# A change to a kernel

A Trainium2 kernel in raw Bass. Each change is traced through the code before it is run; then its result is given, and at the end why.

## The inputs

The reference program's inputs, by name, type and shape:

~~~text
x: float32 [12500, 32]
src: int32 [200000]
dst: int32 [200000]
edge_attr3_2x32: float32 [200000, 2, 32]
L0_gnn_W_l_in: float32 [64, 32]
L0_gnn_b_l_in: float32 [64]
L0_gnn_W_r_in: float32 [64, 32]
L0_gnn_W_l_out: float32 [32, 64]
L0_gnn_b_l_out: float32 [32]
L0_gnn_W_r_out: float32 [32, 64]
L1_gnn_W1: float32 [32, 32]
L1_gnn_b1: float32 [32]
L1_gnn_W2s: float32 [32, 64]
L1_gnn_b2s: float32 [64]
L1_gnn_W2d: float32 [32, 64]
L1_gnn_b2d: float32 [64]
L1_gnn_attn: float32 [1, 2, 32]
~~~

## The kernel

This version passes the check below. Parts that the changes do not touch are left out, as marked.

~~~python
import concourse.bass as bass
from concourse import mybir
from concourse.alu_op_type import AluOpType as ALU
from contextlib import ExitStack
F32 = mybir.dt.float32
I32 = mybir.dt.int32
BF16 = mybir.dt.bfloat16
F16 = mybir.dt.float16
ACT = mybir.ActivationFunctionType
AX = mybir.AxisListType
DVE_ENGINE = [mybir.EngineType.DVE]
SP_ENGINE = [mybir.EngineType.SP]
P = 128
HEAD = 4
K = 4
GROUP = P * K
WINDOW = 128
SLOTS = 4
SG = 2
ST = SG * K
IG = SLOTS * SG
F = 32
HID = 64
H = 2
ROW = HID + H
PART = 7
BEFORE = 3
SROWS = 64
BIG = 1.0e38
EPS = 1e-5
SLOPE = 0.2
SCRATCH = 16432
CLAMPED = "set-up clamps the starts"
NOWHERE = 1 << 20
CLASSES = ((2, 64, 64), (3, 84, 42), (4, 64, 32), (5, 72, 24), (6, 63, 21), (7, 72, 18), (8, 80, 16), (9, 84, 14),
           (10, 96, 12), (11, 66, 11), (12, 50, 10), (13, 99, 9), (14, 18, 9), (14, 48, 8), (15, 64, 8))
FIRST_TILES = 912
HEAD_TILES = sum(tiles for _, tiles, _ in CLASSES)
WIDEST = max(span for span, _, _ in CLASSES)
ALL_HIGHS = 100
BANK = 512
# ... lines 42 to 47 stand in the diff
    tile = 0
    for span, tiles, per_block in CLASSES:
        yield span, slice(tile, tile + tiles), pieces_of(span)
        tile += tiles
def piece_range(pieces):
    own = [tiles for _, tiles, n in class_ranges() if n == pieces]
    return slice(own[0].start, own[-1].stop)
class Head:
    def __init__(self):
        self.blocks, self.units, self.items = [], [], []
        tile = 0
        for span, tiles, per_block in CLASSES:
            pieces = pieces_of(span)
            size = span * ALL_HIGHS // pieces
            for _ in range(tiles // per_block):
                block, first = len(self.blocks), len(self.units)
# ... lines 64 to 68 left out
                    self.items.append({"tiles": list(range(t, t + step)), "span": span, "first": len(self.units),
                                       "last": len(self.units) + len(banks) // 2 - 1})
# ... lines 71 to 80 left out
        self.read, self.blocks = read, head.blocks[:blocks]
# ... lines 82 to 106 left out
        self.steps = len(self.weight) + 8
# ... lines 108 to 112 left out
        whole, at, adds, n, done = sum(self.weight), {}, {}, 0, 0
# ... lines 114 to 125 left out
    rows = groups // K
# ... lines 127 to 132 left out
class Link:
    def __init__(self, engine, sem):
        self.engine, self.sem, self.count, self.base = engine, sem, 0, 0
    def __call__(self, instruction):
        instruction.then_inc(self.sem, 1)
        self.count += 1
        self.engine.wait_ge(self.sem, self.base + self.count)
    def iteration(self, i, per_iteration, before):
        self.base, self.count = i * per_iteration + before, 0
    def after(self, total):
        self.base, self.count = 0, total
def wide(ap, at, shape):
    return ap.unsqueeze(at).to_broadcast(shape)
def build(nc, x, src, dst, edge_attr, wl_in, bl_in, wr_in, wl_out, bl_out, wr_out,
          w1, b1, w2s, b2s, w2d, b2d, attn, out):
    N, E = x.shape[0], src.shape[0]
    IT, G, J, NCH = sizes(N, E)
    LONG = K * GROUP
    NK = NCH * K
    assert NK == ALL_HIGHS
    FULLJ, RESTJ = E // LONG, E % LONG
# ... lines 154 to 164 left out
    with ExitStack() as whole:
        def sb(name, shape, dt=F32, ctx=whole):
            return ctx.enter_context(nc.sbuf_tensor(name, shape, dt))
        by_slot = {stage: [whole.enter_context(nc.semaphore(f"{stage}_gathered{s}")) for s in range(SLOTS)]
# ... lines 169 to 172 left out
        def new_sem(ctx, name):
            sem = ctx.enter_context(nc.semaphore(name))
            spent.append(sem.num)
            return sem
# ... lines 177 to 182 left out
        ident = sb("ident", [P, P])
        iota = sb("iota", [P, WINDOW])
        unit_col = sb("unit_col", [P, 1])
        pid = sb("pid", [P, 1])
        ones = sb("ones", [1, P])
        attn_sb = sb("attn_sb", [P, HID])
        w_in_t = sb("w_in_t", [4 * F, HID])
# ... lines 190 to 192 left out
        w_out_t = sb("w_out_t", [HID, F])
        w_node = sb("w_node", [F + 1, 2 * ROW + F])
        w1_twice = sb("w1_twice", [HID, F])
        table_a = sb("table_a", [P, NCH * GROUP])
        scratch = sb("scratch", [P, SCRATCH])
        nodes = sb("nodes", [P, NCH, K, F])
        rest = sb("rest", [P, NCH, K, F])
        src_idx = sb("src_idx", [P, G + IG, K], I32)
        dst_rel = sb("dst_rel", [P, G + SG, K])
        e_tab = sb("e_tab", [P, BEFORE + G + SROWS, K, H])
        win = sb("win", [1, G], I32)
        head = Head()
        HB, T1 = len(head.blocks), HEAD_TILES
        JH = -(-T1 // 16)
        assert T1 % ST == 0 and NK * 5 <= 512
        HT = JH * 16
# ... lines 209 to 212 left out
        at = COUNTS
        head_key, at = scratch[:, at:at + HT], at + HT
        head_low, at = scratch[:, at:at + HT], at + HT
        count_up, at = scratch[:, at:at + WIDEST * NK // 2].bitcast(F16), at + WIDEST * NK // 2
        sums, at = scratch[:, at:at + 2 * F].rearrange("p (w f) -> p w f", w=2), at + 2 * F
        places, at = scratch[:, at:at + 2 * WINDOW].rearrange("p (w q) -> p w q", w=2), at + 2 * WINDOW
        lows, at = scratch[:, at:at + RING * P].bitcast(BF16).rearrange("p (i w q) -> p i w q", i=RING, w=2), at + RING * P
        assert at <= SCRATCH
        flat_rest = rest[:, :, :, :].rearrange("p c k f -> p (c k) f")
        general = sb("general", [1, 1], I32)
        attn_whole = sb("attn_whole", [P, HID])
        gath = sb("gath", [P, SLOTS, ST, ROW])
        idx_buf = sb("idx_buf", [P, SLOTS, ST], I32)
        onehot = sb("onehot", [P, 2, ST, WINDOW])
        flat_nodes = nodes[:, :, :, :].rearrange("p c k f -> p (c k) f")
        BIG_W = 2 * F + 2 * ROW
        w_big, add_big = (nodes[:, :, :, :].rearrange("p c k f -> p (c k f)")[:, i * BIG_W:(i + 1) * BIG_W]
                          for i in range(2))
        with ExitStack() as ctx:
# ... lines 232 to 238 stand in the diff
            win_f = sb("win_f", [1, G], F32, ctx)
# ... lines 240 to 256 stand in the diff
            ps_b = ctx.enter_context(nc.psum_tensor("ps_b", [P, 512], F32))
# ... lines 258 to 264 stand in the diff
                                  .rearrange("p (c q) -> p c q", q=P)
# ... lines 266 to 272 stand in the diff
            count_i = flat_rest[:, :, :].rearrange("p a f -> p (a f)")[:, 0:WIDEST * NK].bitcast(I32)
            head_win_f = sb("head_win_f", [1, HB], F32, ctx)
            within = sb("within", [P, len(CLASSES)], F32, ctx)
            column_i = sb("column_i", [P, HB], I32, ctx)
# ... lines 277 to 296 stand in the diff
            turned_used = new_sem(ctx, "turned_used")
            w_turned = new_sem(ctx, "w_turned")
            after_loaded, copies_stored, cols_made, bad_ready, bad_turned = (
                new_sem(ctx, n) for n in ("after_loaded", "copies_stored", "cols_made",
                                                             "bad_ready", "bad_turned"))
            win_ready = new_sem(ctx, "win_ready")
            win_spread = new_sem(ctx, "win_spread")
            block = ctx.enter_context(nc.Block())
            @block.gpsimd
            def _(pool):
                pool.iota(iota_i[:, :], [[1, P]], base=0, channel_multiplier=0).then_inc(iotas, 1)
# ... lines 308 to 335 stand in the diff
                             allow_slow_non_contiguous=True).then_inc(after_loaded, 16)
                sp.wait_ge(pads_set, 2)
                full = N // GROUP
                sp.dma_start(nodes[:, 0:full, :, :].rearrange("p c k f -> p c (k f)"),
                             x[0:full * GROUP, :].rearrange("(c p k) f -> p c (k f)", p=P, k=K)).then_inc(x_loaded, 16)
# ... lines 341 to 347 stand in the diff
                sp.wait_ge(around_set, 2)
                at = BEFORE * GROUP
                sp.dma_start(dst_dram[0:at].rearrange("(p q) -> p q", p=P), lead[:, :]).then_inc(copies_stored, 16)
                sp.dma_start(dst_dram[at:at + J * LONG].rearrange("(j q) -> j q", q=LONG), rows_i[0:J, :])\
                  .then_inc(copies_stored, 16)
                sp.dma_start(dst_dram[at + J * LONG:].rearrange("(p q) -> p q", p=P), trail[:, :])\
                  .then_inc(copies_stored, 16)
                sp.wait_ge(copies_stored, 80)
                sp.wait_ge(src_loaded, 48)
                sp.wait_ge(dst_loaded, 48)
                sp.wait_ge(after_loaded, 16)
# ... lines 359 to 364 stand in the diff
                act.dma_start(wr_back[:, :], wr_out).then_inc(w_loaded, 16)
# ... lines 366 to 372 stand in the diff
                act.dma_start(w_node[F:F + 1, 0:HID], b2s.rearrange("(a f) -> a f", a=1)).then_inc(w_loaded, 16)
                act.dma_start(w_node[F:F + 1, ROW:ROW + HID], b2d.rearrange("(a f) -> a f", a=1)).then_inc(w_loaded, 16)
# ... lines 375 to 423 stand in the diff
                                       ALU.logical_shift_left))
# ... lines 425 to 447 stand in the diff
                    starts = start_row[:, tile:tile + tiles]
                    dve.tensor_scalar(limit_row[:, tile:tile + tiles], starts, float(span), None, ALU.add)
                    placed = dve.tensor_scalar(head_win_f[:, b:b + blocks], starts[:, ::per_block], float(N), None,
                                               ALU.min)
                    tile, b = tile + tiles, b + blocks
                link(placed)
                tile, b = 0, 0
# ... lines 455 to 485 stand in the diff
                    blocks = tiles // per_block
                    columns = head_rel[0:per_block * span, b:b + blocks]
                    dve.scalar_tensor_tensor(columns, ps_w[0:per_block * span, 3, b:b + blocks],
                                             within[0:per_block * span, i:i + 1],
# ... lines 490 to 520 stand in the diff
                ends_of_parts = range(PART * IG, min(G, -(-E // GROUP) + 2), PART * IG)
                if ends_of_parts:
                    a, b = ends_of_parts[0], ends_of_parts[-1] + 1
# ... lines 524 to 569 stand in the diff
                b = 0
                for i, (span, tiles, per_block) in enumerate(CLASSES):
                    pe.matmul(ps_w[0:per_block * span, 3, b:b + tiles // per_block],
# ... lines 573 to 578 stand in the diff
                pe.wait_ge(w_loaded, 15 * 16)
                for part in range(4):
# ... lines 581 to 590 stand in the diff
            n0, slots = done // ST, IT * SLOTS - done // ST
            taken, adds = plan.tiles(slots)
            read = plan.read
            lent = sum(1 for step in range(QUARTERS * read) for i, t in taken.get(step, ()) if t == 0)
            def kept_before(b):
                return head.blocks[b]["end"] - plan.first_unit
            with ExitStack() as ctx:
                counts = scratch[:, 0:COUNTS].bitcast(BF16).rearrange("p (w a q) -> p w a q", w=2, a=NK)
                ring = e_tab[:, :, :, :].rearrange("p g k h -> p (g k h)").bitcast(BF16)
# ... lines 600 to 602 left out
                ps_s = ctx.enter_context(nc.psum_tensor(f"{tag}_ps_s", [P, 512], F32))
                sem = lambda n: new_sem(ctx, f"{tag}_{n}")
# ... lines 605 to 611 left out
                opened, padded, cells_made, counted, kept, cut, less, multiplied, summed_up, windowed, \
                    head_added, onehot_ready, summed, tail_added, turned, placed, quarter_used, distant, lent_ready = map(sem, (
                        "opened", "padded", "cells_made", "counted", "kept", "cut", "less", "multiplied",
                        "summed_up", "windowed", "head_added", "onehot_ready", "summed", "tail_added", "turned", "placed",
                        "quarter_used", "distant", "lent_ready"))
                stored = [sem(f"stored{w}") for w in range(2)]
                loaded = [sem(f"loaded{q}") for q in range(2 * QUARTERS)]
# ... lines 619 to 625 stand in the diff
                        pool.sem_inc(opened, 1)
                        for t in range(ST):
                            g, k = (n0 + i) * SG + t // K, t % K
                            pool.indirect_dma_start(
                                out=gath[:, s, t, 0:F], out_offset=None, in_=table_dram,
                                in_offset=bass.IndirectOffsetOnAxis(ap=src_idx[:, g, k:k + 1], axis=0),
                            ).then_inc(gathered[s], 16)
                @block.sync
                def _(sp):
# ... lines 635 to 638 left out
                    for w in range(2 if store else 0):
                        sp.wait_ge(stored[w], (len(plan.blocks) + 1 - w) // 2 * 16)
# ... lines 641 to 651 left out
                def _(act):
                    for i in range(lent):
                        if i >= 2:
                            act.wait_ge(summed, i - 1)
                        for t in range(ST):
                            g, k = (n0 + i) * SG + t // K, t % K
                            far = act.activation(onehot[:, i % 2, t, :], iota[:, :], ACT.Square,
                                                 bias=dst_rel[:, g, k:k + 1], scale=-1.0)
                        far.then_inc(distant, 1)
                        act.wait_ge(distant, i + 1)
                        act.activation(onehot[:, i % 2, :, :], onehot[:, i % 2, :, :], ACT.Relu,
                                       bias=unit_col[:, 0:1], scale=-2.0).then_inc(lent_ready, 1)
                    if values is not None:
                        act.activation(parts[:, :, 0:F], values, ACT.Copy).then_inc(cut, 1)
                    for u, unit in enumerate(head.units[plan.first_unit:plan.end_unit]):
                        b, q, d = unit["block"], unit["size"], unit["span"]
                        if values is not None and u in (4, 8):
                            act.wait_ge(less, u // 4)
                            part = u // 4
                            act.activation(parts[:, :, part * F:(part + 1) * F], carry, ACT.Copy).then_inc(cut, 1)
                        c, odd = divmod(u - TURN, 2)
                        if values is not None and 0 <= c < NCH and not odd:
                            act.wait_ge(turned, c + 1)
                            act.activation(table_a[3 * F:4 * F, c * GROUP:(c + 1) * GROUP]
                                           .rearrange("f (p k) -> f k p", k=K),
                                           ps_s[3 * F:4 * F, :].rearrange("f (k p) -> f k p", k=K), ACT.Copy)\
                               .then_inc(placed, 1)
# ... lines 679 to 691 left out
                        act.activation(to, ps_c[u % 3][:, :, 0:q].rearrange("p h (d a) -> p h a d", d=d),
                                       ACT.Copy).then_inc(kept, 1)
                @block.tensor
                def _(pe):
                    for step in range(plan.steps):
# ... lines 697 to 710 left out
                        if values is not None and 0 <= c < NCH and not odd:
                            if c:
                                pe.wait_ge(placed, c)
# ... lines 714 to 769 left out
                        for i, tile in enumerate(item["tiles"]):
# ... lines 771 to 843 left out
        def general_sum(tag, rows, table, slots, fill, cleared):
            with ExitStack() as ctx:
                rel = sb(f"{tag}_rel", [P, ST], F32, ctx)
                ps = ctx.enter_context(nc.psum_tensor(f"{tag}_ps", [rows, WINDOW], F32))
# ... lines 848 to 1125 left out
        with ExitStack() as ctx:
# ... lines 1127 to 1139 left out
            SPAN = 5
# ... lines 1141 to 1235 left out
        with ExitStack() as ctx:
# ... lines 1237 to 1240 left out
            ps = [ctx.enter_context(nc.psum_tensor(f"ps_n{i}", [P, K, 256], F32)) for i in range(4)]
            sem = lambda n: new_sem(ctx, f"n1_{n}")
            (pads_set, rows_loaded, places_made, places_stored, projected, squared, var_ready, sqrt_done, rec_done,
             taken) = map(sem, ("pads_set", "rows_loaded", "places_made", "places_stored", "projected", "squared",
                                "var_ready", "sqrt_done", "rec_done", "taken"))
# ... lines 1246 to 1369 left out
            bias = sb("bias", [P, SLOTS, ST * H], F32, ctx)
# ... lines 1371 to 1381 left out
            ps_s = ctx.enter_context(nc.psum_tensor("ps_s", [P, K, P], F32))
# ... lines 1383 to 1848 left out
        with ExitStack() as ctx:
            SPAN = 5
# ... lines 1851 to 1855 left out
            ps = [ctx.enter_context(nc.psum_tensor(f"ps_out{g}", [P, 512], F32)) for g in range(8)]
# ... lines 1857 to 1877 left out
            def _(dve):
                link = Link(dve, link_sem)
                def centre(g, rows):
                    v, m = flat_rest[:, rows, :], mean[:, rows]
                    dve.wait_ge(projected, g + 1)
                    for half, lo, hi in ((0, 0, 16), (1, 16, SPAN * K)):
                        part = flat_rest[:, rows.start + lo:rows.start + hi, :]
                        added = dve.tensor_tensor(part, part, ps[g % 4 * 2 + half][:, 0:(hi - lo) * F]
# ... lines 1886 to 1933 left out
~~~

## The check

Each version is built for the chip and then run in the instruction-level simulator with its race detector on. The run must end, and the outputs must be finite and agree with the reference within bounds. A version can fail by a data race, a semaphore race, a deadlock, NaN or inf, wrong values, a read of memory that it has not written, or a refusal by the build. The simulator fills memory that was never written with NaN and refuses most reads of bytes that still belong to an earlier tile. The race detector takes semaphore waits and drains, with what follows from them, as order. Queue order serves between TensorE's matmuls and transposes, except in the row-tile case below; on another engine it does not order a compute instruction's write after an earlier compute instruction's read, whatever the distance. It also counts as data races, when nothing orders them, two engines on one PSUM bank and 32-partition quadrant, reads included; two matmuls from different row tiles of one tiling mode into one bank and quadrant; and two Pool instructions in which different Q7 cores both read or both write the same 16 partitions, the cores being counted from each operand's start partition. A wait on an engine's compute instruction covers its earlier compute instructions. Most reads of SBUF or PSUM bytes last written under another tensor's name are refused, padding included.

## Change 1, to the kernel above

~~~diff
--- before.py
+++ after.py
@@ -42,6 +42,7 @@
 RING = 4
 LEAD = 2
 QUARTERS = 4
+EARLY = SLOTS
 def pieces_of(span):
     return next(n for n in (1, 2, 4) if span * ALL_HIGHS // n <= BANK)
 def class_ranges():
@@ -232,7 +233,8 @@
             rows_i = scratch[:, 0:LONG].bitcast(I32)
             rows_f = scratch[:, LONG:3 * LONG].rearrange("p (w q) -> p w q", w=2)
             src_rows = onehot[:, :, :, :].rearrange("p a b c -> p (a b c)").bitcast(I32)
-            even = FULLJ // 16 * 16
+            even, last = FULLJ // 16 * 16, min(96, FULLJ // 32 * 32)
+            assert even <= last
             iota_i = sb("iota_i", [P, P], I32, ctx)
             pid_i = sb("pid_i", [P, 1], I32, ctx)
             dst_col = sb("dst_col", [P, G, K], F32, ctx)
@@ -240,17 +242,19 @@
             w_rows = sb("w_rows", [HID, 3, HID], F32, ctx)
             lead = sb("lead", [P, BEFORE * GROUP // P], I32, ctx)
             trail = sb("trail", [P, (SROWS + 1) * GROUP // P], I32, ctx)
-            linear = sb("linear", [F + 1, HID], F32, ctx)
+            linear = sb("linear", [F + 1, 2, HID], F32, ctx)
             around_set = new_sem(ctx, "around_set")
             after_i = sb("after_i", [P, 1], I32, ctx)
             after_f = sb("after_f", [P, 1], F32, ctx)
             mark = sb("mark", [1, 1], F32, ctx)
-            lowest = sb("lowest", [P, 1], F32, ctx)
-            bad = sb("bad", [P, 5], F32, ctx)
+            worst = sb("worst", [P, 1], F32, ctx)
+            bad = sb("bad", [P, 8], F32, ctx)
+            zero_col = sb("zero_col", [P, 1], F32, ctx)
+            beyond = sb("beyond", [P, 1], F32, ctx)
             steps = scratch[:, 3 * LONG:4 * LONG]
             steps_end = 4 * LONG
             assert 2 * HT >= G * K
-            reach = scratch[:, steps_end:steps_end + G * K]
+            seen = [scratch[:, at:at + G * K].rearrange("p (g k) -> p g k", k=K) for at in (steps_end, LONG)]
             bad_row = sb("bad_row", [1, P], F32, ctx)
             ps_t = ctx.enter_context(nc.psum_tensor("ps_t", [P, 16, P], F32))
             ps_w = ctx.enter_context(nc.psum_tensor("ps_w", [P, 4, 128], F32))
@@ -258,7 +262,8 @@
             ps_s = ctx.enter_context(nc.psum_tensor("ps_starts", [P, 2, 512], F32))
             CLASS_COLUMNS = len(CLASSES) * P
             assert CLASS_COLUMNS <= 2 * ST * WINDOW
-            start_row, limit_row = (sb(n, [1, HT], F32, ctx) for n in ("start_row", "limit_row"))
+            limit_row = sb("limit_row", [1, HT], F32, ctx)
+            start_row = e_tab[0:1, :, :, :].rearrange("p g k h -> p (g k h)")[:, CLASS_COLUMNS:CLASS_COLUMNS + HT]
             within_f = onehot[0:1, :, :, :].rearrange("p a b c -> p (a b c)")[:, 0:CLASS_COLUMNS]\
                 .rearrange("p (c q) -> p c q", q=P)
             within_i, spread_i = (table_a[0:rows, at:at + CLASS_COLUMNS].bitcast(I32)
@@ -266,7 +271,7 @@
                                   for rows, at in ((1, 0), (64, CLASS_COLUMNS)))
             assert steps_end + 3 * HT <= COUNTS
             low_i, high_i, dst_v = (scratch[:, steps_end + i * HT:steps_end + (i + 1) * HT] for i in range(3))
-            quarter = low_i
+            quarter, offset = low_i, high_i
             low_i, high_i = low_i.bitcast(I32), high_i.bitcast(I32)
             of_rest = flat_rest[:, :, :].rearrange("p a f -> p (a f)")
             src_v = of_rest[:, WIDEST * NK:WIDEST * NK + HT].bitcast(I32)
@@ -277,20 +282,23 @@
             column_f = sb("column_f", [P, HB], F32, ctx)
             spread_f = e_tab[0:64, :, :, :].rearrange("p g k h -> p (g k h)")[:, 0:CLASS_COLUMNS]\
                 .rearrange("p (c q) -> p c q", q=P)
-            within_made, columns_loaded, head_turned, head_used, starts_ready, starts_spread, limits_ready, \
+            within_made, columns_loaded, starts_ready, starts_spread, limits_ready, \
                 limits_spread, within_ready, head_placed, head_spread, limits_used = (
                     new_sem(ctx, n) for n in (
-                        "within_made", "columns_loaded", "head_turned", "head_used", "starts_ready", "starts_spread",
+                        "within_made", "columns_loaded", "starts_ready", "starts_spread",
                         "limits_ready", "limits_spread", "within_ready", "head_placed", "head_spread",
                         "limits_used"))
             pads_set = new_sem(ctx, "pads_set")
+            src_pads, dst_pads, zeroed, steps_made, rel_made, offset_made, checked = (
+                new_sem(ctx, n) for n in ("src_pads", "dst_pads", "zeroed", "steps_made", "rel_made", "offset_made",
+                                          "checked"))
+            full_groups, rest_rows = E // GROUP, E % GROUP // K
+            CHECKS = 4 + 2 * bool(rest_rows)
             src_loaded = new_sem(ctx, "src_loaded")
             dst_loaded = new_sem(ctx, "dst_loaded")
             x_loaded = new_sem(ctx, "x_loaded")
             w_loaded = new_sem(ctx, "w_loaded")
             iotas = new_sem(ctx, "iotas")
-            consts = new_sem(ctx, "consts")
-            src_used = new_sem(ctx, "src_used")
             link_sem = new_sem(ctx, "setup_link")
             rows_ready = new_sem(ctx, "rows_ready")
             turned = new_sem(ctx, "turned")
@@ -308,28 +316,35 @@
                 pool.iota(pid_i[:, :], [[0, 1]], base=0, channel_multiplier=1).then_inc(iotas, 1)
                 pool.memset(nodes[:, N // GROUP:NCH, :, :], 0.0).then_inc(pads_set, 1)
                 pool.memset(w_node[:, :], 0.0).then_inc(pads_set, 1)
+                pool.memset(column_i[:, :], 0).then_inc(pads_set, 1)
                 pool.memset(lead[:, :], -1).then_inc(around_set, 1)
                 pool.memset(trail[:, :], NOWHERE).then_inc(around_set, 1)
-                pool.memset(table_a[0:3 * F, 2 * CLASS_COLUMNS:], 0.0)
-                pool.memset(column_i[:, :], 0).then_inc(pads_set, 1)
+                pool.memset(within_i[:, :, :], 0).then_inc(within_made, 1)
                 pool.iota(count_i, [[1, WIDEST * NK]], base=0, channel_multiplier=0).then_inc(within_made, 1)
-                pool.memset(spread_i, 1).then_inc(within_made, 1)
-                pool.memset(within_i[:, :, :], 0).then_inc(within_made, 1)
                 pool.wait_ge(within_made, 3)
                 for i, (span, _, per_block) in enumerate(CLASSES):
                     pool.iota(spread_i[:, i, 0:per_block * span].rearrange("p (t d) -> p t d", d=span),
                               [[1, per_block], [0, span]], base=0, channel_multiplier=-1).then_inc(within_made, 1)
                     pool.iota(within_i[:, i, 0:per_block * span].rearrange("a (t d) -> a t d", d=span),
                               [[0, per_block], [1, span]], base=0, channel_multiplier=0).then_inc(within_made, 1)
-                pool.wait_ge(within_ready, 1)
-                pool.memset(table_a[0:3 * F, 0:2 * CLASS_COLUMNS], 0.0)
+                pool.wait_ge(turned_used, 2)
+                for i in range(EARLY):
+                    for t in range(ST):
+                        g, k = (FIRST_TILES // ST + i) * SG + t // K, t % K
+                        pool.indirect_dma_start(
+                            out=gath[:, i, t, 0:F], out_offset=None, in_=x,
+                            in_offset=bass.IndirectOffsetOnAxis(ap=src_idx[:, g, k:k + 1], axis=0),
+                        ).then_inc(by_slot["sum_x"][i], 16)
             @block.sync
             def _(sp):
-                sp.wait_ge(consts, 1)
-                for rows, values, landed in ((rows_i, dst, dst_loaded), (src_rows, src, src_loaded)):
-                    for lo, hi in ((0, even), (even, FULLJ)):
-                        sp.dma_start(rows[lo:hi, :], values[lo * LONG:hi * LONG].rearrange("(j q) -> j q", q=LONG))\
-                          .then_inc(landed, 16)
+                loads = ((src_rows, src, src_loaded, src_pads), (rows_i, dst, dst_loaded, dst_pads))
+                for rows, values, landed, _ in loads:
+                    sp.dma_start(rows[0:even, :], values[0:even * LONG].rearrange("(j q) -> j q", q=LONG))\
+                      .then_inc(landed, 16)
+                for rows, values, landed, pads in loads:
+                    sp.wait_ge(pads, 1)
+                    sp.dma_start(rows[even:FULLJ, :], values[even * LONG:FULLJ * LONG].rearrange("(j q) -> j q", q=LONG))\
+                      .then_inc(landed, 16)
                     sp.dma_start(rows[FULLJ:FULLJ + 1, 0:RESTJ],
                                  values[FULLJ * LONG:E].rearrange("(j q) -> j q", q=RESTJ)).then_inc(landed, 16)
                 sp.dma_start(after_i[0:FULLJ, :], dst[LONG:E:LONG].rearrange("(j a) -> j a", a=1),
@@ -341,7 +356,7 @@
                 left = (N - full * GROUP) // K
                 sp.dma_start(nodes[0:left, full, :, :].rearrange("p k f -> p (k f)"),
                              x[full * GROUP:N, :].rearrange("(p k) f -> p (k f)", k=K)).then_inc(x_loaded, 16)
-                sp.wait_ge(rows_ready, 1)
+                sp.wait_ge(rows_ready, 2)
                 sp.dma_start(drow_dram, rows_f[0:J, 1, :]).then_inc(copies_stored, 16)
                 sp.wait_ge(cols_made, 1)
                 sp.dma_start(dcol_dram, dst_col[:, :, :].rearrange("p g k -> p (g k)")).then_inc(copies_stored, 16)
@@ -359,6 +374,14 @@
                 sp.wait_ge(x_loaded, 32)
             @block.scalar
             def _(act):
+                tile, b = 0, 0
+                act.wait_ge(pads_set, 3)
+                for span, tiles, per_block in CLASSES:
+                    blocks = tiles // per_block
+                    act.dma_start(column_i[0:per_block, b:b + blocks],
+                                  dst[tile * P:(tile + tiles) * P:P].rearrange("(b t) -> t b", b=blocks),
+                                  allow_slow_non_contiguous=True).then_inc(columns_loaded, 16)
+                    tile, b = tile + tiles, b + blocks
                 act.dma_start(w_rows[0:HID, 0, 0:F], wl_in).then_inc(w_loaded, 16)
                 act.dma_start(w_rows[0:HID, 1, 0:F], wr_in).then_inc(w_loaded, 16)
                 act.dma_start(w_rows[0:F, 2, :], wl_out).then_inc(w_loaded, 16)
@@ -366,7 +389,6 @@
                 act.dma_start(b_in[:, :], bl_in.rearrange("(f a) -> f a", a=1)).then_inc(w_loaded, 16)
                 act.dma_start(b_out[3 * F:4 * F, :], bl_out.rearrange("(f a) -> f a", a=1)).then_inc(w_loaded, 16)
                 act.dma_start(attn_sb[:, :], attn.rearrange("a h f -> a (h f)").to_broadcast([P, HID])).then_inc(w_loaded, 16)
-                act.wait_ge(pads_set, 2)
                 act.dma_start(w_node[0:F, 0:HID], w2s).then_inc(w_loaded, 16)
                 act.dma_start(w_node[0:F, ROW:ROW + HID], w2d).then_inc(w_loaded, 16)
                 act.dma_start(w_node[0:F, 2 * ROW:2 * ROW + F], w1).then_inc(w_loaded, 16)
@@ -375,49 +397,74 @@
                 act.dma_start(w_node[F:F + 1, 2 * ROW:2 * ROW + F], b1.rearrange("(a f) -> a f", a=1)).then_inc(w_loaded, 16)
                 act.dma_start(w1_twice[0:F, :], w1).then_inc(w_loaded, 16)
                 act.dma_start(w1_twice[F:HID, :], w1).then_inc(w_loaded, 16)
-                tile, b = 0, 0
-                act.wait_ge(pads_set, 3)
-                for span, tiles, per_block in CLASSES:
-                    blocks = tiles // per_block
-                    act.dma_start(column_i[0:per_block, b:b + blocks],
-                                  dst[tile * P:(tile + tiles) * P:P].rearrange("(b t) -> t b", b=blocks),
-                                  allow_slow_non_contiguous=True).then_inc(columns_loaded, 16)
-                    tile, b = tile + tiles, b + blocks
+                act.wait_ge(rows_ready, 1)
+                nothing = zero_col[0:3 * F, 0:1]
+                act.activation(table_a[0:3 * F, 2 * CLASS_COLUMNS:],
+                               nothing.to_broadcast([3 * F, NCH * GROUP - 2 * CLASS_COLUMNS]), ACT.Copy)\
+                   .then_inc(zeroed, 1)
+                act.wait_ge(within_ready, 1)
+                act.activation(table_a[0:3 * F, 0:2 * CLASS_COLUMNS], nothing.to_broadcast([3 * F, 2 * CLASS_COLUMNS]),
+                               ACT.Copy).then_inc(zeroed, 1)
+                act.wait_ge(steps_made, 1)
+                act.activation(steps[0:J, :], steps[0:J, :], ACT.Relu, scale=-1.0, accum_out=bad[0:J, 0:1])\
+                   .then_inc(checked, 1)
+                act.wait_ge(rel_made, 1)
+                act.activation(seen[0][:, 0:full_groups, :], dst_rel[:, 0:full_groups, :], ACT.Relu, scale=-1.0,
+                               accum_out=bad[:, 1:2]).then_inc(checked, 1)
+                act.activation(seen[1][:, 0:full_groups, :], dst_rel[:, 0:full_groups, :], ACT.Relu,
+                               bias=beyond[:, 0:1], accum_out=bad[:, 2:3]).then_inc(checked, 1)
+                if rest_rows:
+                    partial = dst_rel[0:rest_rows, full_groups, :]
+                    act.activation(seen[0][0:rest_rows, full_groups, :], partial, ACT.Relu, scale=-1.0,
+                                   accum_out=bad[0:rest_rows, 5:6]).then_inc(checked, 1)
+                    act.activation(seen[1][0:rest_rows, full_groups, :], partial, ACT.Relu,
+                                   bias=beyond[0:rest_rows, 0:1], accum_out=bad[0:rest_rows, 6:7]).then_inc(checked, 1)
+                act.wait_ge(offset_made, 1)
+                act.activation(dst_v[:, 0:T1], dst_v[:, 0:T1], ACT.Relu, bias=unit_col[:, 0:1], accum_out=bad[:, 4:5])\
+                   .then_inc(checked, 1)
                 act.wait_ge(w_loaded, 15 * 16)
                 act.wait_ge(columns_loaded, len(CLASSES) * 16)
             @block.vector
             def _(dve):
                 link = Link(dve, link_sem)
-                last = min(96, FULLJ // 32 * 32)
-                link(dve.memset(src_rows[last:P, :], 0))
-                link(dve.memset(rows_i[last:P, :], NOWHERE))
+                dve.memset(src_rows[last:J, RESTJ:LONG], 0).then_inc(src_pads, 1)
+                dve.memset(rows_i[last:J, RESTJ:LONG], NOWHERE).then_inc(dst_pads, 1)
                 link(dve.memset(after_i[:, :], NOWHERE))
-                dve.memset(ones[:, :], 1.0).then_inc(consts, 1)
+                dve.memset(ones[:, :], 1.0)
+                dve.memset(unit_col[:, :], 1.0)
+                dve.memset(zero_col[:, :], 0.0)
+                dve.memset(beyond[:, :], 1.0 - WINDOW)
+                dve.memset(bad[:, :], 0.0)
+                dve.memset(src_idx[:, G:G + IG, :], 0)
+                dve.memset(dst_rel[:, G:G + SG, :], float(NOWHERE))
                 dve.wait_ge(iotas, 2)
-                dve.tensor_copy(iota[:, :], iota_i[:, 0:WINDOW])
-                dve.memset(unit_col[:, :], 1.0)
                 link(dve.tensor_copy(pid[:, :], pid_i[:, :]))
                 link(dve.tensor_scalar(ident[:, :], iota_i[:, :], pid[:, 0:1], None, ALU.is_equal))
-                dve.memset(bad[:, :], 0.0)
+                dve.tensor_copy(iota[:, :], iota_i[:, 0:WINDOW])
+                dve.memset(spread_i, 1).then_inc(within_made, 1)
+                dve.wait_ge(src_loaded, 48)
+                dve.tensor_copy(rows_f[0:J, 0, :], src_rows[0:J, :]).then_inc(rows_ready, 1)
                 dve.wait_ge(dst_loaded, 48)
-                link(dve.tensor_copy(rows_f[0:J, 1, :], rows_i[0:J, :]))
-                dve.wait_ge(src_loaded, 48)
-                link(dve.tensor_copy(rows_f[0:J, 0, :], src_rows[0:J, :]))
-                dve.memset(ones[:, :], 1.0).then_inc(rows_ready, 1)
-                dve.wait_ge(turned, 1)
-                dve.tensor_copy(src_idx[:, 0:G, :].rearrange("p (j c) k -> p j (c k)", c=K),
-                                ps_t[:, :, 0:J].rearrange("p a j -> p j a")).then_inc(turned_used, 1)
-                dve.memset(src_idx[:, G:G + IG, :], 0)
-                dve.wait_ge(turned, 2)
-                link(dve.tensor_copy(dst_col[:, :, :].rearrange("p (j c) k -> p j (c k)", c=K),
-                                     ps_t[:, :, 0:J].rearrange("p a j -> p j a")))
+                dve.tensor_copy(rows_f[0:J, 1, :], rows_i[0:J, :]).then_inc(rows_ready, 1)
+                def turned_half(to, v, count):
+                    half = v % 2
+                    dve.wait_ge(turned, v + 1)
+                    return dve.tensor_copy(to[:, :, half * 8:(half + 1) * 8],
+                                           ps_t[:, half * 8:(half + 1) * 8, 0:count].rearrange("p a j -> p j a"))\
+                        .then_inc(turned_used, 1)
+                by_row = lambda ap: ap[:, 0:G, :].rearrange("p (j c) k -> p j (c k)", c=K)
+                for v in (0, 1):
+                    turned_half(by_row(src_idx), v, J)
+                for v in (2, 3):
+                    turned_half(by_row(dst_col), v, J)
+                dve.wait_ge(turned_used, 4)
                 link(dve.tensor_scalar(win_f[:, :], dst_col[0:1, :, 0], float(N), None, ALU.min))
                 dve.tensor_copy(win[:, :], win_f[:, :]).then_inc(win_ready, 1)
                 dve.memset(mark[:, :], 1.0).then_inc(cols_made, 1)
-                dve.wait_ge(head_turned, 1)
-                dve.tensor_copy(src_v[:, :].rearrange("p (j c) -> p j c", c=16),
-                                ps_t[:, :, 0:JH].rearrange("p a j -> p j a")).then_inc(head_used, 1)
-                dve.wait_ge(head_used, 1)
+                by_tile = lambda ap: ap[:, :].rearrange("p (j c) -> p j c", c=16)
+                for v in (4, 5):
+                    turned_half(by_tile(src_v), v, JH)
+                dve.wait_ge(turned_used, 6)
                 link(dve.tensor_scalar(low_i[:, :], src_v[:, :], 2, P - 1, ALU.logical_shift_right, ALU.bitwise_and))
                 dve.tensor_copy(head_low[:, :], low_i[:, :])
                 link(dve.tensor_scalar(high_i[:, :], src_v[:, :], 9, 2, ALU.logical_shift_right,
@@ -425,23 +472,15 @@
                 link(dve.tensor_scalar(src_v[:, :], src_v[:, :], K - 1, None, ALU.bitwise_and))
                 link(dve.tensor_tensor(src_v[:, :], high_i[:, :], src_v[:, :], ALU.add))
                 link(dve.tensor_copy(head_key[:, :], src_v[:, :]))
-                for pieces in (2, 4):
-                    own = piece_range(pieces)
-                    link(dve.tensor_scalar(quarter[:, own], head_key[:, own], float(NK // pieces), None, ALU.is_ge))
-                    for i in range(2, pieces):
-                        link(dve.scalar_tensor_tensor(quarter[:, own], head_key[:, own], float(NK // pieces * i),
-                                                      quarter[:, own], ALU.is_ge, ALU.add))
-                for span, own, pieces in class_ranges():
-                    if pieces > 1:
-                        keyed = dve.scalar_tensor_tensor(head_key[:, own], quarter[:, own],
-                                                         float(NK // pieces * (span - 1)), head_key[:, own],
-                                                         ALU.mult, ALU.add)
-                link(keyed)
-                dve.wait_ge(head_turned, 2)
-                link(dve.tensor_copy(dst_v[:, :].rearrange("p (j c) -> p j c", c=16),
-                                     ps_t[:, :, 0:JH].rearrange("p a j -> p j a")))
+                for v in (6, 7):
+                    turned_half(by_tile(dst_v), v, JH)
+                dve.wait_ge(turned_used, 8)
                 dve.tensor_copy(start_row[:, :], dst_v[0:1, :]).then_inc(starts_ready, 1)
-                dve.wait_ge(starts_ready, 1)
+                dve.wait_ge(within_made, 3 + 2 * len(CLASSES))
+                dve.tensor_scalar(spread_f, spread_i, 0, None, ALU.is_equal)
+                dve.wait_ge(columns_loaded, len(CLASSES) * 16)
+                dve.tensor_copy(column_f[:, :], column_i[:, :])
+                dve.tensor_copy(within_f[:, :, :], within_i[:, :, :]).then_inc(within_ready, 1)
                 tile, b = 0, 0
                 for span, tiles, per_block in CLASSES:
                     blocks = tiles // per_block
@@ -455,31 +494,46 @@
                 for span, tiles, per_block in CLASSES:
                     blocks = tiles // per_block
                     limits = limit_row[:, tile:tile + tiles].rearrange("a (b t) -> a b t", b=blocks)
-                    placed = dve.scalar_tensor_tensor(
+                    dve.scalar_tensor_tensor(
                         limits, wide(head_win_f[:, b:b + blocks], 2, [1, blocks, per_block]), float(WINDOW), limits,
                         ALU.add, ALU.min)
                     tile, b = tile + tiles, b + blocks
-                link(placed)
                 dve.tensor_copy(head_win[:, :], head_win_f[:, :]).then_inc(limits_ready, 1)
+                for pieces in (2, 4):
+                    own = piece_range(pieces)
+                    link(dve.tensor_scalar(quarter[:, own], head_key[:, own], float(NK // pieces), None, ALU.is_ge))
+                    for i in range(2, pieces):
+                        link(dve.scalar_tensor_tensor(quarter[:, own], head_key[:, own], float(NK // pieces * i),
+                                                      quarter[:, own], ALU.is_ge, ALU.add))
+                for span, own, pieces in class_ranges():
+                    if pieces > 1:
+                        dve.scalar_tensor_tensor(head_key[:, own], quarter[:, own], float(NK // pieces * (span - 1)),
+                                                 head_key[:, own], ALU.mult, ALU.add)
                 dve.wait_ge(starts_spread, 1)
-                link(dve.tensor_tensor(dst_v[:, 0:T1], dst_v[:, 0:T1],
-                                       ps_s[:, :, :].rearrange("p a q -> p (a q)")[:, 0:T1], ALU.subtract))
+                dve.tensor_tensor(offset[:, 0:T1], dst_v[:, 0:T1],
+                                  ps_s[:, :, :].rearrange("p a q -> p (a q)")[:, 0:T1], ALU.subtract)\
+                   .then_inc(limits_used, 1)
+                dve.wait_ge(limits_used, 1)
                 for pieces in (1, 2, 4):
                     own = piece_range(pieces)
-                    keyed = dve.scalar_tensor_tensor(head_key[:, own], dst_v[:, own], float(NK // pieces),
-                                                     head_key[:, own], ALU.mult, ALU.add)
-                link(keyed)
-                link(dve.tensor_tensor(dst_v[:, 0:T1], dst_v[:, 0:T1],
-                                       ps_s[:, :, :].rearrange("p a q -> p (a q)")[:, 0:T1], ALU.add))
-                dve.memset(mark[:, :], 1.0).then_inc(limits_used, 1)
-                dve.wait_ge(within_made, 3 + 2 * len(CLASSES))
+                    dve.scalar_tensor_tensor(head_key[:, own], offset[:, own], float(NK // pieces), head_key[:, own],
+                                             ALU.mult, ALU.add)
+                dve.wait_ge(win_spread, 1)
+                dve.tensor_tensor(dst_rel[:, 0:G, :], dst_col[:, :, :], wide(ps_b[:, 0:G], 2, [P, G, K]), ALU.subtract)\
+                   .then_inc(rel_made, 1)
+                dve.wait_ge(after_loaded, 16)
+                link(dve.tensor_copy(after_f[:, :], after_i[:, :]))
+                dve.tensor_tensor(steps[0:J, 0:LONG - 1], rows_f[0:J, 1, 1:LONG], rows_f[0:J, 1, 0:LONG - 1],
+                                  ALU.subtract)
+                dve.tensor_tensor(steps[0:J, LONG - 1:LONG], after_f[0:J, :], rows_f[0:J, 1, LONG - 1:LONG],
+                                  ALU.subtract).then_inc(steps_made, 1)
                 dve.tensor_copy(count_up, count_i)
-                dve.tensor_scalar(spread_f, spread_i, 0, None, ALU.is_equal)
-                dve.wait_ge(columns_loaded, len(CLASSES) * 16)
-                dve.tensor_copy(column_f[:, :], column_i[:, :])
-                dve.tensor_copy(within_f[:, :, :], within_i[:, :, :]).then_inc(within_ready, 1)
+                dve.wait_ge(limits_spread, 1)
+                dve.tensor_tensor(dst_v[:, 0:T1], dst_v[:, 0:T1],
+                                  ps_s[:, :, :].rearrange("p a q -> p (a q)")[:, 0:T1], ALU.subtract)\
+                   .then_inc(offset_made, 1)
                 dve.wait_ge(head_spread, 1)
-                link(dve.tensor_copy(within[:, :], ps_w[:, 0, 0:len(CLASSES)]))
+                dve.tensor_copy(within[:, :], ps_w[:, 0, 0:len(CLASSES)])
                 link(dve.tensor_copy(head_rel[:, :], ps_w[:, 1, 0:HB]))
                 b = 0
                 for i, (span, tiles, per_block) in enumerate(CLASSES):
@@ -490,31 +544,21 @@
                                              columns, ALU.add, ALU.subtract)
                     b += blocks
                 dve.memset(mark[:, :], 1.0).then_inc(head_placed, 1)
-                dve.wait_ge(win_spread, 1)
-                dve.tensor_tensor(dst_rel[:, 0:G, :], dst_col[:, :, :],
-                                  wide(ps_b[:, 0:G], 2, [P, G, K]), ALU.subtract)
-                dve.memset(dst_rel[:, G:G + SG, :], float(NOWHERE))
-                dve.wait_ge(after_loaded, 16)
-                link(dve.tensor_copy(after_f[:, :], after_i[:, :]))
-                link(dve.tensor_tensor(steps[0:J, 0:LONG - 1], rows_f[0:J, 1, 1:LONG], rows_f[0:J, 1, 0:LONG - 1],
-                                       ALU.subtract))
-                link(dve.tensor_tensor(steps[0:J, LONG - 1:LONG], after_f[0:J, :], rows_f[0:J, 1, LONG - 1:LONG],
-                                       ALU.subtract))
-                link(dve.tensor_reduce(lowest[0:J, :], steps[0:J, :], AX.X, ALU.min))
-                link(dve.tensor_scalar(bad[0:J, 0:1], lowest[0:J, :], 0.0, None, ALU.is_lt))
-                real = dst_rel[:, 0:G, :].rearrange("p g k -> p (g k)")
-                link(dve.tensor_reduce(lowest[:, :], real, AX.X, ALU.min))
-                link(dve.tensor_scalar(bad[:, 1:2], lowest[:, :], 0.0, None, ALU.is_lt))
-                link(dve.scalar_tensor_tensor(reach, real, float(NOWHERE // 2), real, ALU.is_lt, ALU.mult))
-                link(dve.tensor_reduce(lowest[:, :], reach, AX.X, ALU.max))
-                link(dve.tensor_scalar(bad[:, 2:3], lowest[:, :], float(WINDOW), None, ALU.is_ge))
-                dve.wait_ge(limits_spread, 1)
-                link(dve.tensor_tensor(dst_v[:, 0:T1], dst_v[:, 0:T1],
-                                       ps_s[:, :, :].rearrange("p a q -> p (a q)")[:, 0:T1], ALU.subtract))
-                link(dve.tensor_reduce(lowest[:, :], dst_v[:, 0:T1], AX.X, ALU.max))
-                link(dve.tensor_scalar(bad[:, 4:5], lowest[:, :], 0.0, None, ALU.is_ge))
-                link(dve.tensor_reduce(lowest[:, :], bad[:, :], AX.X, ALU.max))
-                dve.tensor_copy(bad[:, 3:4], lowest[:, :]).then_inc(bad_ready, 1)
+                dve.wait_ge(w_loaded, 15 * 16)
+                link(dve.tensor_copy(attn_whole[:, :], attn_sb[:, :]))
+                dve.tensor_scalar(attn_sb[:, :], attn_sb[:, :], 1.0 - SLOPE, None, ALU.mult)
+                for i, first in enumerate((0, ROW)):
+                    dve.tensor_tensor(linear[:, i, :], w_node[:, first:first + HID], attn_whole[0:F + 1, :], ALU.mult)
+                link(dve.memset(mark[:, :], 1.0))
+                link(dve.tensor_scalar(linear[:, :, :], linear[:, :, :], SLOPE, None, ALU.mult))
+                for i, first in enumerate((0, ROW)):
+                    dve.tensor_reduce(w_node[:, first + HID:first + ROW],
+                                      linear[:, i, :].rearrange("p (h f) -> p h f", h=H), AX.X, ALU.add)
+                dve.wait_ge(w_turned, 1)
+                dve.tensor_copy(w_in_t[:, :], ps_w[:, 2, 0:HID])
+                dve.tensor_copy(w_out_t[:, :], ps_w[0:HID, 2, HID:HID + F])
+                dve.wait_ge(checked, CHECKS)
+                dve.tensor_reduce(worst[:, :], bad[:, :], AX.X, ALU.max).then_inc(bad_ready, 1)
                 dve.wait_ge(bad_turned, 1)
                 link(dve.tensor_copy(bad_row[:, :], ps_b[0:1, 0:P]))
                 link(dve.tensor_reduce(bad_row[:, 0:1], bad_row[:, :], AX.X, ALU.max))
@@ -524,46 +568,36 @@
                     link(dve.tensor_tensor(bad_row[:, 1:1 + len(ends_of_parts)], win_f[:, a:b:PART * IG],
                                            win_f[:, a - 2:b - 2:PART * IG], ALU.is_equal))
                     link(dve.tensor_reduce(bad_row[:, 0:1], bad_row[:, 0:1 + len(ends_of_parts)], AX.X, ALU.max))
-                dve.tensor_copy(general[:, :], bad_row[:, 0:1])
-                dve.wait_ge(w_loaded, 15 * 16)
-                link(dve.tensor_copy(attn_whole[:, :], attn_sb[:, :]))
-                link(dve.tensor_scalar(attn_sb[:, :], attn_sb[:, :], 1.0 - SLOPE, None, ALU.mult))
-                for first in (0, ROW):
-                    link(dve.tensor_tensor(linear[:, :], w_node[:, first:first + HID], attn_whole[0:F + 1, :], ALU.mult))
-                    link(dve.tensor_scalar(linear[:, :], linear[:, :], SLOPE, None, ALU.mult))
-                    link(dve.tensor_reduce(w_node[:, first + HID:first + ROW],
-                                           linear[:, :].rearrange("p (h f) -> p h f", h=H), AX.X, ALU.add))
-                dve.wait_ge(w_turned, 1)
-                dve.tensor_copy(w_in_t[:, :], ps_w[:, 2, 0:HID])
-                dve.tensor_copy(w_out_t[:, :], ps_w[0:HID, 2, HID:HID + F])
+                dve.tensor_scalar(general[:, :], bad_row[:, 0:1], 1.0, None, ALU.min)
             @block.tensor
             def _(pe):
+                def turn(v):
+                    which, half = divmod(v, 2)
+                    if v >= 2:
+                        pe.wait_ge(turned_used, v - 1)
+                    for a in range(half * 8, (half + 1) * 8):
+                        if which < 2:
+                            c, k = divmod(a, K)
+                            t = pe.transpose(ps_t[:, a, 0:J], rows_f[0:J, which, c * GROUP + k:(c + 1) * GROUP:K],
+                                             ident[0:J, 0:J])
+                        else:
+                            t = pe.transpose(ps_t[:, a, 0:JH], rows_f[0:JH, which - 2, a * P:(a + 1) * P],
+                                             ident[0:JH, 0:JH])
+                    t.then_inc(turned, 1)
                 pe.wait_ge(rows_ready, 1)
-                for which in range(2):
-                    if which:
-                        pe.wait_ge(turned_used, 1)
-                    for c in range(K):
-                        for k in range(K):
-                            t = pe.transpose(ps_t[:, c * K + k, 0:J],
-                                             rows_f[0:J, which, c * GROUP + k:(c + 1) * GROUP:K], ident[0:J, 0:J])
-                    t.then_inc(turned, 1)
-                for which in range(2):
-                    if which:
-                        pe.wait_ge(head_used, 1)
-                    else:
-                        pe.wait_ge(win_ready, 1)
-                    for c in range(16):
-                        t = pe.transpose(ps_t[:, c, 0:JH], rows_f[0:JH, which, c * P:(c + 1) * P], ident[0:JH, 0:JH])
-                    t.then_inc(head_turned, 1)
+                turn(0)
+                turn(1)
+                pe.wait_ge(rows_ready, 2)
+                for v in range(2, 6):
+                    turn(v)
+                pe.wait_ge(win_ready, 1)
+                pe.matmul(ps_b[:, 0:G], ones[0:1, :], win_f[0:1, :], start=True, stop=True).then_inc(win_spread, 1)
+                turn(6)
+                turn(7)
                 pe.wait_ge(starts_ready, 1)
                 pe.matmul(ps_s[:, 0, 0:512], ones[0:1, :], start_row[0:1, 0:512], start=True, stop=True)
                 pe.matmul(ps_s[:, 1, 0:T1 - 512], ones[0:1, :], start_row[0:1, 512:T1], start=True, stop=True)\
                   .then_inc(starts_spread, 1)
-                pe.wait_ge(limits_used, 1)
-                pe.wait_ge(limits_ready, 1)
-                pe.matmul(ps_s[:, 0, 0:512], ones[0:1, :], limit_row[0:1, 0:512], start=True, stop=True)
-                pe.matmul(ps_s[:, 1, 0:T1 - 512], ones[0:1, :], limit_row[0:1, 512:T1], start=True, stop=True)\
-                  .then_inc(limits_spread, 1)
                 pe.wait_ge(within_ready, 1)
                 for i in range(len(CLASSES)):
                     pe.transpose(ps_w[:, 0, i:i + 1], within_f[0:1, i, :], ident[0:1, 0:1])
@@ -573,6 +607,11 @@
                               spread_f[0:per_block, i, 0:per_block * span],
                               column_f[0:per_block, b:b + tiles // per_block], start=True, stop=True)
                     b += tiles // per_block
+                pe.wait_ge(limits_used, 1)
+                pe.wait_ge(limits_ready, 1)
+                pe.matmul(ps_s[:, 0, 0:512], ones[0:1, :], limit_row[0:1, 0:512], start=True, stop=True)
+                pe.matmul(ps_s[:, 1, 0:T1 - 512], ones[0:1, :], limit_row[0:1, 512:T1], start=True, stop=True)\
+                  .then_inc(limits_spread, 1)
                 pe.matmul(ps_w[:, 1, 0:HB], ones[0:1, :], head_win_f[0:1, :], start=True, stop=True)\
                   .then_inc(head_spread, 1)
                 pe.wait_ge(head_placed, 1)
@@ -581,10 +620,8 @@
                     pe.matmul(ps_w[part * F:(part + 1) * F, 2, 0:HID], w_rows[0:HID, part // 3, 0:F],
                               ident[0:HID, 0:HID], start=True, stop=True)
                 pe.transpose(ps_w[0:HID, 2, HID:HID + F], w_rows[0:F, 2, :], ident[0:F, 0:F]).then_inc(w_turned, 1)
-                pe.wait_ge(win_ready, 1)
-                pe.matmul(ps_b[:, 0:G], ones[0:1, :], win_f[0:1, :], start=True, stop=True).then_inc(win_spread, 1)
                 pe.wait_ge(bad_ready, 1)
-                pe.transpose(ps_b[0:1, 0:P], bad[:, 3:4], ident[:, :]).then_inc(bad_turned, 1)
+                pe.transpose(ps_b[0:1, 0:P], worst[:, :], ident[:, :]).then_inc(bad_turned, 1)
         TURN = 150
         def segment_sum_pass(tag, table_dram, values, carry, plan, store):
             done = plan.blocks[-1]["tile"] + plan.blocks[-1]["tiles"]
@@ -619,7 +656,7 @@
                 block = ctx.enter_context(nc.Block())
                 @block.gpsimd
                 def _(pool):
-                    for i in range(slots):
+                    for i in range(EARLY if values is not None else 0, slots):
                         s = i % SLOTS
                         if i >= SLOTS:
                             pool.wait_ge(summed, i - SLOTS + 1)
~~~

### Trace

1. Hunks in order.
   - `EARLY = SLOTS` (4).
   - `last` moves up beside `even`, with `assert even <= last`.
   - `linear` gains a middle dimension; `worst`, `zero_col` and `beyond` are new; `bad` has 8 columns; `seen` gives two scratch views.
   - `start_row` moves into `e_tab`; `offset` aliases `high_i`.
   - Semaphores `consts`, `src_used`, `head_turned` and `head_used` go; `src_pads`, `dst_pads`, `zeroed`, `steps_made`, `rel_made`, `offset_made` and `checked` come.
   - Pool: memsets reordered, four early gather rounds added.
   - SP: loads split, with waits on the pad semaphores.
   - ACT: column loads first, then zeroing of `table_a` and the checks by Relu with `accum_out`.
   - DVE: reordered, with halves of `ps_t`.
   - PE: `turn(v)` for v = 0 to 7, window matmul earlier.
   - `segment_sum_pass`: the gather loop starts at `EARLY` when `values is not None`.

2. Sizes. The class tiles sum to 1024, so T1 = 1024, JH = 64, HT = 1024. LONG is 2048. `CLASS_COLUMNS` is 15*128 = 1920. E is `src.shape[0]`, 200000. `start_row` takes `e_tab` columns 1920 to 2943, beside `spread_f` in 0 to 1919, so those two are disjoint.

3. SP loads. Can a pad memset collide with a load? The first loads write rows 0 to even-1, and the memsets start at row `last`, with `even <= last` asserted. The second loads write rows even to FULLJ and come behind `sp.wait_ge(pads, 1)`. For `src_rows` the increment is on its own memset, `.then_inc(src_pads, 1)`; for `rows_i` it is `.then_inc(dst_pads, 1)`. Both row buffers close on those lines.

4. The next SP instruction is `sp.dma_start(after_i[0:FULLJ, :], dst[LONG:E:LONG]...)`, printed directly after the loop. What orders it after the memset of `after_i`? Formerly SP began with `sp.wait_ge(consts, 1)`, and `consts` was incremented by a memset issued after `link(dve.memset(after_i[:, :], NOWHERE))`. That wait is gone. The DVE order is now:
   - `dve.memset(src_rows[last:J, RESTJ:LONG], 0).then_inc(src_pads, 1)`
   - `dve.memset(rows_i[last:J, RESTJ:LONG], NOWHERE).then_inc(dst_pads, 1)`
   - `link(dve.memset(after_i[:, :], NOWHERE))`

   A wait on `dst_pads` covers the second instruction and whatever precedes it. The `after_i` memset is third. Its own increment goes to `link_sem`, which only DVE waits on.

5. Could another wait on SP reach it? Before the `after_i` DMA, SP waits for `src_pads` 1 and `dst_pads` 1 and nothing else. SP's `pads_set` wait comes after that DMA and is incremented by Pool. In the other direction, DVE waits on no DMA before the memset. So a DVE write of partitions 0 to 127 of `after_i` and a DMA write of partitions 0 to FULLJ-1 have no order in either direction. DMA issue order on SP does not help, because the memset is on another engine. This is a write-write data race on `after_i`, present on every schedule. In time the memset of one column very probably ends before the DMA writes, so the values may well be right; the missing order remains.

6. Transposes by halves. One half of `ps_t` is 8*128*4 = 4096 bytes, two whole banks. v=0 and v=1 write separate halves. v=2 waits `turned_used` 1, v=3 waits 2, and v=7 waits 6, each being the copy-out of that half's earlier use. PE and DVE therefore sit in different banks, and the waits hold.

7. Early gathers. Pool waits `turned_used` 2, which covers both halves of `src_idx[:, 0:G]` and the earlier memset of its tail. Destination slots 0 to 3 of `gath` are distinct; each receives 8 increments of 16 on its own `by_slot["sum_x"][i]`, as the skipped loop trips would have given. How the later pass picks `gathered` is left out.

8. `table_a` zeroing. ACT waits `rows_ready` 1, incremented after the `zero_col`, `beyond`, `unit_col` and `bad` memsets on DVE, so those are covered. The lower columns wait for `within_ready`, whose DVE instruction follows the reads of `spread_i` and `within_i`; these in turn waited for all 33 `within_made` increments. It closes.

9. Checks on ACT. `seen[0]` lies over `low_i` and `high_i`. Is `offset` still being read? DVE's `head_key` updates come before the `rel_made` instruction, and ACT waits for `rel_made`, so those reads are covered. `seen[1]` lies over `rows_f` row 0, last read by PE in turns 4 and 5; DVE waited `turned` 6 before `rel_made`. `steps` waits `steps_made`, `dst_v` waits `offset_made`. The final reduce waits `checked` for `CHECKS`, matching four or six increments, all on ACT.

10. `start_row` on DVE. Its copy increments `starts_ready`, but DVE no longer waits for that before `dve.tensor_scalar(limit_row..., starts, ...)`. Three other DVE instructions stand between: `spread_f`, `column_f` and `within_f`. The Trainium skill's Vector engine page warns that a read straight after a write on this engine can be stale and reports that one intervening op removed it in measurement. That is weaker than a semaphore, and the check takes semaphore waits and drains, with what follows from them, as order, so this is a second suspicion.

11. PSUM bank of `ps_w`. DVE reads columns groups 0 and 1 after `head_spread` and group 3 before `head_placed`; PE writes group 2 only after `pe.wait_ge(head_placed, 1)`. `ps_s` limits wait for `limits_used`, attached to the DVE read of `ps_s`. `ps_b` is rewritten after `bad_ready`, later than the DVE read. No conflict appears there.

12. Deadlock. DVE's `starts_spread` wait needs `starts_ready`, already given; `checked` needs ACT, whose inputs all come earlier on DVE; `turned_used` 2 frees Pool after its own iotas. No cycle shows.

13. Weighing. The `after_i` pair is certain on every schedule and arises near the start of set-up, ahead of the doubt of step 10. The forecast is a data race between the DVE memset of `after_i` and the SP DMA into it.

Verdict before the run: it fails with a data race (chance of passing: 7 in 100).

### Result

The version failed with a data race.

~~~text
RaceCondition: Single-core race (core 0)
WRITE(after_i) without proper synchronization with prior op WRITE(after_i) which is DVE instruction #3, but this WRITE is only synchronized with DVE instructions through #2. The current op is SDMA packets on HWDGE queue of SP (qSPDynamicHW) engines 0 (#6 on engine 0).
Prior Instruction I-268 : DVE Memset out=[dt.int32@after_i_set:[[1, 128], [1, 1]]] mode=Const constant=1048576  update:S[setup_link]++1
Current Instruction I-199 :  SP DMACopy out=[dt.int32@after_i_set:[[1, 97], [1, 1]]] in=[dt.int32@in_dst_set+2048:[[2048, 97], [1, 1]]] queue=qSPDynamicHW mode=Copy oob_is_err=True cce_op=AluOpType.bypass single_packet=False ant_dge_precooked=True  update:S[after_loaded]+=16
~~~

## Trying a fix

Step 4 found this race: the memset of `after_i` is DVE instruction #3, while `dst_pads` sits on #2, and SP's copy into 97 partitions waits for no later one. The repair can put that memset under a pad increment; moving it first does so without a new semaphore. Step 10's dropped `starts_ready` wait and the `opened` increments lost with four skipped trips are mended too.

~~~diff
--- before.py
+++ after.py
@@ -428,7 +428,7 @@
             def _(dve):
                 link = Link(dve, link_sem)
+                link(dve.memset(after_i[:, :], NOWHERE))
                 dve.memset(src_rows[last:J, RESTJ:LONG], 0).then_inc(src_pads, 1)
                 dve.memset(rows_i[last:J, RESTJ:LONG], NOWHERE).then_inc(dst_pads, 1)
-                link(dve.memset(after_i[:, :], NOWHERE))
                 dve.memset(ones[:, :], 1.0)
                 dve.memset(unit_col[:, :], 1.0)
@@ -482,4 +482,5 @@
                 dve.tensor_copy(column_f[:, :], column_i[:, :])
                 dve.tensor_copy(within_f[:, :, :], within_i[:, :, :]).then_inc(within_ready, 1)
+                dve.wait_ge(starts_ready, 1)
                 tile, b = 0, 0
                 for span, tiles, per_block in CLASSES:
@@ -657,4 +658,6 @@
                 @block.gpsimd
                 def _(pool):
+                    for i in range(EARLY if values is not None else 0):
+                        pool.sem_inc(opened, 1)
                     for i in range(EARLY if values is not None else 0, slots):
                         s = i % SLOTS
~~~

With `after_i` set first, the waits of SP for `src_pads` and `dst_pads` both cover it, and its link wait needs only DVE itself. The wait for `starts_ready` follows its own increment, so it cannot block. `opened` again reaches `slots`, whatever the left-out lines wait for. The main risk is a second fault hidden behind the first, in the reordered set-up or in how the left-out pass takes the early gathers. Chance of passing: 80 in 100.

The patched version passed the check.

The pass confirms that the `after_i` memset, moved ahead of both pad increments, removes the race; the patched version was not run on a chip. The patch cures the fault and keeps the change's overlap, though the pad memsets now wait behind `link`; by the same rule the place just before the `rows_i` memset, without `link`, would also do. No run tested the `starts_ready` wait alone.

## Why change 1 failed

The deciding rule is the check's: a wait on an engine's compute instruction covers its earlier compute instructions, not later ones. Before the change, SP's `sp.wait_ge(consts, 1)` protected these lines: `dve.memset(ones[:, :], 1.0)` raised `consts` behind the `after_i` memset, so every SP load came after it.

On a chip the outcome is unclear. Engines synchronise only through semaphores, by the Trainium skill's architecture page. Its DMA page puts HWDGE first byte at about 0.6 µs, and the memset is one column, so it likely lands first, but nothing guarantees it. If the memset landed late, the row-end steps would be computed from `NOWHERE` and could miss a descending edge (not run).

The trace in hindsight. The forecast reached the real cause, and steps 4 and 5 decided it; both hold.

Step 7 rests on a left-out line for how the later pass chooses `gathered`, and it passes over `pool.sem_inc(opened, 1)`, which the skipped trips also drop. The patched version restores the count, so its pass does not tell whether the check needs it.

Step 10's doubt about `start_row` is not settled either: the failing run names only `after_i`, and the patched version has `dve.wait_ge(starts_ready, 1)` before that loop. Whether the check needs that wait was not run. The pass of the patched version agrees, for the checker, with steps 6, 8, 9, 11 and 12.

To carry over. When a broad start-up wait is replaced by narrower semaphores, list every instruction that stood behind the old wait, DMAs included, and confirm that each earlier access it must follow is still ordered before it. That holds where the access is a compute instruction's, issued, on its engine, no later than the compute instruction carrying an increment that the later instruction's own engine still waits for ahead of it, or where another chain of waits orders the two.
